# Bank-granular handoff of transposed rows from the tensor engine to the layer-norm statistics

A Trainium2 kernel in raw Bass, reviewed for correctness before it was run.

## The reference

~~~python
import numpy as np
import jax
import jax.numpy as jnp
def _softmax(x, axis=-1):
    return jax.nn.softmax(x, axis=axis)
def _gelu(x):
    return jax.nn.gelu(x, approximate=True)
def _silu(x):
    return jax.nn.silu(x)
def _sigmoid(x):
    return jax.nn.sigmoid(x)
def _layernorm(x, axis=-1, eps=1e-05):
    m = jnp.mean(x, axis=axis, keepdims=True)
    v = jnp.var(x, axis=axis, keepdims=True)
    return (x - m) / jnp.sqrt(v + eps)
def _scatter_add(tgt, idx, src, axis=0):
    return tgt.at[idx].add(src)
def _segment_sum(src, seg, n):
    return jax.ops.segment_sum(src, seg, n)
kernel_name = 'mk_adj_preln_d1_adj_r2_ef0f2d'
def setup_inputs(seed: int=0):
    np.random.seed(seed)
    _w = jnp.asarray
    def _rec_inputs():
        import jax
        import jax.numpy as jnp
        _gk = jax.random.key(seed)
        x = -0.0005207 + 1.001 * jax.random.normal(jax.random.fold_in(_gk, 1), (8192, 128), jnp.float32)
        _w = (1.0 + jnp.arange(8192, dtype=jnp.float32)) ** (-0.5)
        _w = _w / _w.mean()
        _pij = jnp.clip(0.000244141 * _w[:, None] * _w[None, :], 0.0, 1.0)
        _a = jax.random.uniform(jax.random.fold_in(_gk, 2), (8192, 8192)) < _pij
        _a = jnp.logical_or(_a, jnp.eye(8192, dtype=bool))
        _af = _a.astype(jnp.float32)
        _af = _af * jax.random.uniform(jax.random.fold_in(_gk, 3), (8192, 8192), jnp.float32, 0.05, 1)
        adj = _af
        return (x, adj)
    x, adj = _rec_inputs()
    def _L0_gnn_setup():
        import jax, jax.numpy as jnp
        import numpy as np
        ALPHA = 0.1
        N, F = (8192, 128)
        key = jax.random.key(seed)
        k1, k2, k3 = jax.random.split(key, 3)
        x = jax.random.normal(k1, (N, F), dtype=jnp.float32)
        adj = jax.random.uniform(k2, (N, N), dtype=jnp.float32)
        h = jax.random.normal(k3, (N, F), dtype=jnp.float32)
        return {'x': x, 'adj': adj, 'h': h}
    _L0_gnn_all = _L0_gnn_setup()
    _L0_gnn_in = {k: v for k, v in _L0_gnn_all.items() if k in ('h',)}
    del _L0_gnn_all
    return {'x': x, 'adj': adj, 'L0_gnn_h': _L0_gnn_in['h']}
def reference(x, adj, L0_gnn_h):
    import jax
    import jax.numpy as jnp
    def _L0_gnn_ref(x, adj, h):
        import jax, jax.numpy as jnp
        import numpy as np
        ALPHA = 0.1
        N, F = (8192, 128)
        return (1.0 - ALPHA) * (adj @ x) + ALPHA * h
    h = jnp.maximum(_layernorm(x, axis=-1), 0.0)
    x = x + _L0_gnn_ref(h, adj, L0_gnn_h)
    return x
_drawn_inputs = setup_inputs
def setup_inputs(seed=0):
    import zlib
    import numpy as np
    out = dict(_drawn_inputs(seed))
    spreads = {}
    factors = {}
    for name, (base, spread) in spreads.items():
        noise = np.random.default_rng([zlib.crc32(name.encode()), seed]).standard_normal(out[name].shape)
        drawn = base * np.exp(spread * noise) if base else spread * noise
        out[name] = jnp.asarray(drawn.astype(out[name].dtype))
    for name, factor in factors.items():
        out[name] = (out[name] * factor).astype(out[name].dtype)
    return out
~~~

## The kernel before

This version failed with a data race:

~~~text
PsumBankConflict: PSUM bank conflict (core 0): DVE READ(rows) and the earlier PE WRITE(rows) both use PSUM bank 2, partitions 0-31, and nothing orders them: the earlier instruction is PE instruction #4 and engine DVE is only synchronized with PE instructions through #1. Two engines may not access one 2048-byte PSUM bank within the same 32-partition quadrant at the same time, reads included and whether or not their bytes overlap (here partitions 0-127 on PE and 0-127 on DVE): the bank is one single-ported RAM per partition and the hardware does not arbitrate. On trn2 the NEFF runs to completion and NRT reports TRAINIUM_NC_ERROR_TYPE_PSUM_COLLISION (NRT_EXEC_COMPLETED_WITH_ERR, code 1004), a colliding read can return corrupted data and a colliding Activation or DVE write is mostly dropped; measured for every pairing of a PE write, an Activation read or write and a DVE read or write in one block, clean across quadrants and across banks. Order the two with a semaphore wait, or put them on different banks. (neuron-cc's scheduler fences such pairs, in a pass concourse does not run; Tile serializes the accesses to each PSUM bank.)
Prior Instruction I-292 :  PE Matmult out=[dt.float32@rows_set+384:[[2048, 128], [1, 128]]] in=[dt.float32@identity_set:[[128, 128], [1, 128]], dt.float32@x_sb_set+384:[[8192, 128], [1, 128]]] start_tensor_calc=True stop_tensor_calc=True is_transpose=True tile_size=(128, 128) tile_position=(0, 0)  update:S[rows_ready]++1
[cut]
~~~

~~~python
from contextlib import ExitStack
import concourse.bass as bass
from concourse import mybir
F32 = mybir.dt.float32
F32R = mybir.dt.float32r
ALU = mybir.AluOpType
ACT = mybir.ActivationFunctionType
ALPHA = 0.1
EPS = 1e-05
P = 128
BM = 512
TILES_U = 4
SPLIT = (3, 2)
TILES_G = TILES_U * len(SPLIT)
SPLIT_G = sum(SPLIT)
FEWER = {14:2}
FIRST = 12
LAST = 15
RING = 8
EARLY = 4
SLOTS = 2
HALF = 4096.0
BELOW = 1.0 - 2.0 ** -13
def gnn_layer(nc, adj_t, x_t, h_t, out_t):
    GROUPS, F = x_t.shape[0], x_t.shape[1]
    BLOCKS, UNITS = adj_t.shape[0], adj_t.shape[1]
    KT = GROUPS * TILES_G
    BT = BM // P
    LAPS = UNITS // RING
    assert F == P and UNITS * TILES_U == KT and BLOCKS * BT == KT and UNITS % RING == 0 and UNITS % len(SPLIT) == 0
    PARTS = [SPLIT[u % len(SPLIT)] for u in range(UNITS)]
    PART0 = [sum(PARTS[:u]) for u in range(UNITS)]
    NSPLIT = [FEWER.get(u, n) for u, n in enumerate(PARTS)]
    assert FIRST % SLOTS == 0
    def split_units(i, u):
        return i * UNITS + (u - FIRST)
    with ExitStack() as ctx:
        def sb(name, shape, dt=F32):
            return ctx.enter_context(nc.sbuf_tensor(name, shape, dt))
        def sem(name):
            return ctx.enter_context(nc.semaphore(name))
        x_sb = sb("x_sb", [P, KT, P])
        plain_h = sb("plain_h", [P, KT - sum(PARTS), F])
        h1_sb = sb("h1_sb", [P, sum(PARTS), F], F32R)
        h2_sb = sb("h2_sb", [P, sum(PARTS), F], F32R)
        e_sb = sb("e_sb", [P, sum(PARTS), F], F32R)
        adj_sb = sb("adj_sb", [P, RING, TILES_U, BM])
        early_h = sb("early_h", [P, EARLY * SPLIT_G, F])
        a1_sb = sb("a1_sb", [P, SLOTS, max(SPLIT), BM], F32R)
        a2_sb = sb("a2_sb", [P, SLOTS, max(SPLIT), BM], F32R)
        d_sb = sb("d_sb", [P, SLOTS, max(SPLIT), BM], F32R)
        base_sb = sb("base_sb", [P, BM])
        identity = sb("identity", [P, P])
        small_sb = sb("small_sb", [P, BM])
        out_sb = sb("out_sb", [P, BM])
        stats = sb("stats", [P, TILES_G, 6])
        mean2 = sb("mean2", [P, TILES_G])
        shift = sb("shift", [P, TILES_G])
        gap = sb("gap", [P, TILES_G])
        gap2 = sb("gap2", [P, TILES_G])
        spread = sb("spread", [P, TILES_G])
        within = sb("within", [P, TILES_G])
        var = sb("var", [P, TILES_G])
        std = sb("std", [P, TILES_G])
        rough = sb("rough", [P, TILES_G])
        square = sb("square", [P, TILES_G])
        error = sb("error", [P, TILES_G])
        rstd = sb("rstd", [P, TILES_G])
        large = ctx.enter_context(nc.psum_tensor("large", [P, BM], F32))
        small = ctx.enter_context(nc.psum_tensor("small", [P, BM], F32))
        rows = ctx.enter_context(nc.psum_tensor("rows", [P, 2 * TILES_G, F], F32))
        begin_loaded = sem("begin_loaded")
        x_loaded = [sem(f"x_loaded{g}") for g in range(GROUPS)]
        end_loaded = sem("end_loaded")
        adj_loaded = [sem(f"adj_loaded{j}") for j in range(RING)]
        rows_ready = sem("rows_ready")
        cleared = sem("cleared")
        identity_ready = sem("identity_ready")
        base_loaded = sem("base_loaded")
        unit_used = sem("unit_used")
        ln_step = sem("ln_step")
        var_ready = sem("var_ready")
        std_ready = sem("std_ready")
        rstd_ready = sem("rstd_ready")
        scale_ready = sem("scale_ready")
        h_ready = sem("h_ready")
        h1_ready = sem("h1_ready")
        e_ready = sem("e_ready")
        h_split = sem("h_split")
        a1_ready = sem("a1_ready")
        a2_ready = sem("a2_ready")
        d_ready = sem("d_ready")
        a1_free = sem("a1_free")
        small_ready = sem("small_ready")
        small_copied = sem("small_copied")
        large_copied = sem("large_copied")
        base_summed = sem("base_summed")
        partly_summed = sem("partly_summed")
        out_ready = sem("out_ready")
        stored = sem("stored")
        block = ctx.enter_context(nc.Block())
        @block.sync
        def _(sp):
            def load_x(g):
                sp.dma_start(x_sb[:, g * TILES_G:(g + 1) * TILES_G, :], x_t[g]).then_inc(x_loaded[g], 16)
            def load_unit(i, u):
                sp.dma_start(adj_sb[:, u % RING, :, :], adj_t[i, u]).then_inc(adj_loaded[u % RING], 16)
            def load_base(i):
                sp.dma_start(base_sb[:, :], h_t[i]).then_inc(base_loaded, 16)
            x_ahead = {0: [1], 1: [2, 3], 2: [4], 3: [5], 4: [6], 5: [7]}
            half = TILES_G // 2
            sp.dma_start(x_sb[:, 0:half, :], x_t[0, :, 0:half * P]).then_inc(begin_loaded, 16)
            sp.dma_start(x_sb[:, half:TILES_G, :], x_t[0, :, half * P:TILES_G * P]).then_inc(x_loaded[0], 16)
            for u in range(UNITS):
                if u >= RING:
                    sp.wait_ge(unit_used, u - RING + 1)
                load_unit(0, u)
                for g in x_ahead.get(u, []):
                    load_x(g)
            load_base(0)
            def load_block_unit(i, u):
                sp.wait_ge(unit_used, i * UNITS + (u - RING + 1))
                load_unit(i, u)
                if u == RING + 4:
                    sp.wait_ge(out_ready, i)
                    load_base(i)
            with sp.Fori(1, BLOCKS - 1) as i:
                for u in range(UNITS):
                    load_block_unit(i, u)
            for u in range(UNITS - 1):
                load_block_unit(BLOCKS - 1, u)
            sp.wait_ge(unit_used, BLOCKS * UNITS - RING)
            half = TILES_U // 2
            for at, loaded in ((0, adj_loaded[(UNITS - 1) % RING]), (half, end_loaded)):
                sp.dma_start(adj_sb[:, (UNITS - 1) % RING, at:at + half, :],
                             adj_t[BLOCKS - 1, UNITS - 1, :, at:at + half, :]).then_inc(loaded, 16)
        @block.gpsimd
        def _(pool):
            nc.gpsimd.memset(identity[:, :], 0.0).then_inc(cleared, 1)
            pool.wait_ge(cleared, 1)
            nc.gpsimd.affine_select(out=identity[:, :], in_=identity[:, :], compare_op=ALU.not_equal, fill=1.0,
                                    base=0, pattern=[[-1, P]], channel_multiplier=1).then_inc(identity_ready, 1)
            for g in range(GROUPS):
                pool.wait_ge(e_ready, g + 1)
                part = e_sb[:, g * SPLIT_G:(g + 1) * SPLIT_G, :]
                nc.gpsimd.tensor_scalar(part, part.bitcast(F32), HALF, 1.0, ALU.mult, ALU.mult).then_inc(h_split, 1)
        @block.tensor
        def _(pe):
            def turn(g):
                pe.wait_ge(begin_loaded if g == 0 else x_loaded[g], 16)
                if g >= 2:
                    pe.wait_ge(h_ready, (g - 1) * TILES_G)
                for k in range(TILES_G):
                    if g == 0 and k == TILES_G // 2:
                        pe.wait_ge(x_loaded[0], 16)
                    nc.tensor.transpose(rows[:, g % 2 * TILES_G + k, :], x_sb[:, g * TILES_G + k, :],
                                        identity[:, :]).then_inc(rows_ready, 1)
            def stationary(u, k):
                if k >= PARTS[u]:
                    return plain_h[:, u * TILES_U - PART0[u] + k - PARTS[u], :]
                return early_h[:, PART0[u] % (EARLY * SPLIT_G) + k, :]
            def split_products(i, u, first, last):
                s, n, count = u % SLOTS, NSPLIT[u], split_units(i, u) + 1
                if first and not isinstance(i, int):
                    pe.wait_ge(small_copied, i)
                pe.wait_ge(a1_ready, count)
                for k in range(n):
                    nc.tensor.matmul(small[:, :], h1_sb[:, PART0[u] + k, :], a1_sb[:, s, k, :],
                                     start=(first and k == 0), stop=False)
                pe.wait_ge(a2_ready, count)
                for k in range(n):
                    mm = nc.tensor.matmul(small[:, :], h2_sb[:, PART0[u] + k, :], a2_sb[:, s, k, :],
                                          start=False, stop=(last and k == n - 1))
                if last:
                    mm.then_inc(small_ready, 1)
                if first and not isinstance(i, int):
                    pe.wait_ge(large_copied, i)
                pe.wait_ge(d_ready, count)
                for k in range(n):
                    mm = nc.tensor.matmul(large[:, :], e_sb[:, PART0[u] + k, :], d_sb[:, s, k, :],
                                          start=(u == 0 and k == 0), stop=False)
                    if k == 0:
                        mm.then_inc(a1_free, 1)
                return mm
            def plain_products(i, u, k0, k1=TILES_U):
                for k in range(k0, k1):
                    mm = nc.tensor.matmul(large[:, :], stationary(u, k), adj_sb[:, u % RING, k, :],
                                          start=(u == 0 and k == 0), stop=(u == UNITS - 1 and k == TILES_U - 1))
                return mm
            def mixed_unit(i, u, first, last):
                loaded = (adj_loaded[u % RING], i * (16 * LAPS) + 16 * (u // RING + 1))
                if first or last:
                    split_products(i, u, first, last)
                    pe.wait_ge(*loaded)
                    mm = plain_products(i, u, NSPLIT[u])
                else:
                    pe.wait_ge(*loaded)
                    plain_products(i, u, NSPLIT[u])
                    mm = split_products(i, u, first, last)
                mm.then_inc(unit_used, 1)
            pe.wait_ge(identity_ready, 1)
            turn(0)
            turn(1)
            for u in range(UNITS):
                if 2 <= u + 1 < GROUPS:
                    turn(u + 1)
                if u < FIRST:
                    pe.wait_ge(adj_loaded[u % RING], 16 * (u // RING + 1))
                    for k in range(TILES_U):
                        pe.wait_ge(h_ready, u * TILES_U + k + 1)
                        mm = plain_products(0, u, k, k + 1)
                    mm.then_inc(unit_used, 1)
                else:
                    if u % len(SPLIT) == 0:
                        pe.wait_ge(h_split, u // len(SPLIT) + 1)
                    mixed_unit(0, u, u == FIRST, u == UNITS - 1)
            with pe.Fori(1, BLOCKS - 1) as i:
                for u in range(UNITS):
                    mixed_unit(i, u, u == 0, u == UNITS - 1)
            pe.wait_ge(small_copied, BLOCKS - 1)
            pe.wait_ge(large_copied, BLOCKS - 1)
            for u in range(LAST):
                mixed_unit(BLOCKS - 1, u, u == 0, u == LAST - 1)
            for u in range(LAST, UNITS):
                pe.wait_ge(adj_loaded[u % RING], (BLOCKS - 1) * (16 * LAPS) + 16 * (u // RING + 1))
                if u < UNITS - 1:
                    plain_products(BLOCKS - 1, u, 0).then_inc(unit_used, 1)
            plain_products(BLOCKS - 1, UNITS - 1, 0, TILES_U // 2)
            pe.wait_ge(end_loaded, 16)
            plain_products(BLOCKS - 1, UNITS - 1, TILES_U // 2).then_inc(unit_used, 1)
        @block.scalar
        def _(act):
            def deviation(g):
                act.wait_ge(var_ready, g + 1)
                nc.scalar.activation(std[:, :], var[:, :], ACT.Sqrt).then_inc(std_ready, 1)
            def normalise(g):
                act.wait_ge(scale_ready, g + 1)
                for k in range(TILES_G):
                    j, t = k // TILES_U, k % TILES_U
                    if t < SPLIT[j]:
                        tile = early_h[:, bass.ds(g % EARLY * SPLIT_G + sum(SPLIT[:j]) + t, 1), :]
                    else:
                        at = j * TILES_U - sum(SPLIT[:j + 1]) + t
                        tile = plain_h[:, bass.ds(g * (TILES_G - SPLIT_G) + at, 1), :]
                    nc.scalar.activation(tile, rows[:, bass.ds(g % 2 * TILES_G + k, 1), :], ACT.Relu,
                                         scale=rstd[:, k:k + 1], bias=shift[:, k:k + 1]).then_inc(h_ready, 1)
            def leading_h(g):
                act.wait_ge(h_ready, g * TILES_G + TILES_G)
                nc.scalar.activation(h1_sb[:, bass.ds(g * SPLIT_G, SPLIT_G), :],
                                     early_h[:, bass.ds(g % EARLY * SPLIT_G, SPLIT_G), :], ACT.Copy,
                                     scale=BELOW / HALF).then_inc(h1_ready, 1)
            deviation(0)
            normalise(0)
            with act.Fori(1, EARLY) as g:
                deviation(g)
                leading_h(g - 1)
                normalise(g)
            with act.Fori(EARLY, GROUPS) as g:
                deviation(g)
                leading_h(g - 1)
                act.wait_ge(unit_used, (g - EARLY + 1) * len(SPLIT))
                normalise(g)
            leading_h(GROUPS - 1)
            def copy_small(i):
                act.wait_ge(small_ready, i)
                nc.scalar.activation(small_sb[:, :], small[:, :], ACT.Copy,
                                     scale=(1.0 - ALPHA) * (HALF + 1.0)).then_inc(small_copied, 1)
            def copy_large(i):
                act.wait_ge(unit_used, i * UNITS)
                nc.scalar.activation(out_sb[:, :], large[:, :], ACT.Copy,
                                     scale=1.0 - ALPHA).then_inc(large_copied, 1)
            def store(i):
                act.wait_ge(out_ready, i)
                act.dma_start(out_t[i - 1], out_sb[:, :]).then_inc(stored, 16)
            def leading_part(i, u):
                s, n = u % SLOTS, NSPLIT[u]
                act.wait_ge(adj_loaded[u % RING], i * (16 * LAPS) + 16 * (u // RING + 1))
                act.wait_ge(a1_free, split_units(i, u) + 1)
                nc.scalar.activation(a1_sb[:, s, 0:n, :], adj_sb[:, u % RING, 0:n, :],
                                     ACT.Copy, scale=BELOW).then_inc(a1_ready, 1)
            def rest(i, u):
                if u == 0:
                    copy_small(i)
                if u == 1:
                    copy_large(i)
                if u == 8:
                    store(i)
                if u == UNITS - 1:
                    act.wait_ge(stored, i * 16)
            for u in range(FIRST, UNITS):
                leading_part(0, u)
            with act.Fori(1, BLOCKS - 1) as i:
                for u in range(UNITS):
                    leading_part(i, u)
                    rest(i, u)
            for u in range(UNITS):
                if u < LAST:
                    leading_part(BLOCKS - 1, u)
                rest(BLOCKS - 1, u)
            copy_small(BLOCKS)
            store(BLOCKS)
            act.wait_ge(stored, 16 * BLOCKS)
        @block.vector
        def _(dve):
            dve.sem_inc(a1_free, SLOTS)
            def normalisation(g):
                STEPS = 6
                for k in range(TILES_G):
                    dve.wait_ge(rows_ready, g * TILES_G + (k + 1))
                    last = nc.vector.bn_stats(stats[:, k, :], rows[:, bass.ds(g % 2 * TILES_G + k, 1), :])
                last.then_inc(ln_step, 1)
                dve.wait_ge(ln_step, g * STEPS + 1)
                nc.vector.tensor_tensor(gap[:, :], stats[:, :, 1], stats[:, :, 4], ALU.subtract)
                nc.vector.tensor_tensor(spread[:, :], stats[:, :, 2], stats[:, :, 5], ALU.add)
                nc.vector.tensor_tensor(mean2[:, :], stats[:, :, 1], stats[:, :, 4],
                                        ALU.add).then_inc(ln_step, 1)
                dve.wait_ge(ln_step, g * STEPS + 2)
                nc.vector.tensor_scalar(within[:, :], spread[:, :], 1.0 / F, EPS, ALU.mult, ALU.add)
                nc.vector.scalar_tensor_tensor(gap2[:, :], gap[:, :], 0.25, gap[:, :],
                                               ALU.mult, ALU.mult).then_inc(ln_step, 1)
                dve.wait_ge(ln_step, g * STEPS + 3)
                nc.vector.tensor_tensor(var[:, :], within[:, :], gap2[:, :], ALU.add).then_inc(var_ready, 1)
                dve.wait_ge(std_ready, g + 1)
                nc.vector.reciprocal(rough[:, :], std[:, :]).then_inc(ln_step, 1)
                dve.wait_ge(ln_step, g * STEPS + 4)
                nc.vector.tensor_tensor(square[:, :], rough[:, :], rough[:, :], ALU.mult).then_inc(ln_step, 1)
                dve.wait_ge(ln_step, g * STEPS + 5)
                nc.vector.scalar_tensor_tensor(error[:, :], square[:, :], -0.5, var[:, :],
                                               ALU.mult, ALU.mult).then_inc(ln_step, 1)
                dve.wait_ge(ln_step, g * STEPS + 6)
                if not isinstance(g, int):
                    dve.wait_ge(h_ready, g * TILES_G)
                nc.vector.scalar_tensor_tensor(rstd[:, :], error[:, :], 1.5, rough[:, :],
                                               ALU.add, ALU.mult).then_inc(rstd_ready, 1)
                dve.wait_ge(rstd_ready, g + 1)
                nc.vector.scalar_tensor_tensor(shift[:, :], mean2[:, :], -0.5, rstd[:, :],
                                               ALU.mult, ALU.mult).then_inc(scale_ready, 1)
            def trailing_h(g):
                dve.wait_ge(h1_ready, g + 1)
                part = bass.ds(g * SPLIT_G, SPLIT_G)
                h1 = h1_sb[:, part, :].bitcast(F32)
                h = early_h[:, bass.ds(g % EARLY * SPLIT_G, SPLIT_G), :]
                nc.vector.scalar_tensor_tensor(h2_sb[:, part, :], h1, -HALF, h, ALU.mult, ALU.add)
                nc.vector.scalar_tensor_tensor(e_sb[:, part, :], h1, -(HALF + 1.0), h,
                                               ALU.mult, ALU.add).then_inc(e_ready, 1)
            normalisation(0)
            with dve.Fori(1, GROUPS) as g:
                normalisation(g)
                trailing_h(g - 1)
            trailing_h(GROUPS - 1)
            def base(i):
                dve.wait_ge(base_loaded, i * 16 + 16)
                nc.vector.scalar_tensor_tensor(base_sb[:, :], base_sb[:, :], ALPHA, x_sb[:, bass.ds(i * BT, BT), :],
                                               ALU.mult, ALU.add).then_inc(base_summed, 1)
            def finish(i, at_end=False):
                dve.wait_ge(base_summed, i)
                dve.wait_ge(small_copied, i)
                nc.vector.tensor_tensor(base_sb[:, :], base_sb[:, :], small_sb[:, :],
                                        ALU.add).then_inc(partly_summed, 1)
                dve.wait_ge(partly_summed, i)
                if at_end:
                    dve.wait_ge(unit_used, BLOCKS * UNITS)
                    nc.vector.scalar_tensor_tensor(out_sb[:, :], large[:, :], 1.0 - ALPHA, base_sb[:, :],
                                                   ALU.mult, ALU.add).then_inc(out_ready, 1)
                    return
                dve.wait_ge(large_copied, i)
                nc.vector.tensor_tensor(out_sb[:, :], out_sb[:, :], base_sb[:, :],
                                        ALU.add).then_inc(out_ready, 1)
            def trailing_parts(i, u):
                s, n, count = u % SLOTS, NSPLIT[u], split_units(i, u) + 1
                a = adj_sb[:, u % RING, 0:n, :]
                a1 = a1_sb[:, s, 0:n, :].bitcast(F32)
                dve.wait_ge(a1_ready, count)
                if not (isinstance(i, int) and i == 0 and u < FIRST + SLOTS):
                    dve.wait_ge(unit_used, i * UNITS + (u - SLOTS + 1))
                nc.vector.tensor_tensor(a2_sb[:, s, 0:n, :], a, a1, ALU.subtract).then_inc(a2_ready, 1)
                nc.vector.scalar_tensor_tensor(d_sb[:, s, 0:n, :], a1, 1.0 + 1.0 / HALF, a,
                                               ALU.mult, ALU.subtract).then_inc(d_ready, 1)
            for u in range(FIRST, UNITS):
                trailing_parts(0, u)
            base(0)
            with dve.Fori(1, BLOCKS - 1) as i:
                for u in range(UNITS):
                    trailing_parts(i, u)
                    if u == 2:
                        finish(i)
                    if u == 12:
                        base(i)
            for u in range(LAST):
                trailing_parts(BLOCKS - 1, u)
                if u == 2:
                    finish(BLOCKS - 1)
                if u == 12:
                    base(BLOCKS - 1)
            finish(BLOCKS, at_end=True)
def kernel(x, adj, L0_gnn_h):
    import numpy as np
    import concourse.bacc as bacc
    from concourse.bass_utils import run_bass_kernel_spmd
    x, adj, h = (np.asarray(a) for a in (x, adj, L0_gnn_h))
    N, F = x.shape
    blocks, units = N // BM, N // (P * TILES_U)
    def transposed(a, rows):
        return np.ascontiguousarray(a.reshape(-1, rows, F).transpose(0, 2, 1))
    arrays = {
        "adj_t": np.ascontiguousarray(adj.reshape(blocks, BM, units, TILES_U, P).transpose(0, 2, 4, 3, 1)),
        "x_t": transposed(x, TILES_G * P),
        "h_t": transposed(h, BM),
    }
    nc = bacc.Bacc("TRN2", target_bir_lowering=False, num_devices=1,
                   dynamic_dma_scratch_size=1024)
    args = [nc.dram_tensor(name, a.shape, F32, kind="ExternalInput").ap() for name, a in arrays.items()]
    out = nc.dram_tensor("out_t", (blocks, F, BM), F32, kind="ExternalOutput").ap()
    gnn_layer(nc, *args, out)
    r = run_bass_kernel_spmd(nc, [arrays], core_ids=[0])
    return np.ascontiguousarray(r.results[0]["out_t"].transpose(0, 2, 1).reshape(N, F))
~~~

## The change

The kernel transposes each group of eight x tiles into PSUM tensor `rows`, takes layer-norm statistics there on the Vector engine, and normalises from there on the Scalar engine. The change signals `rows_ready` once per four transposes, which is one 2 KiB bank, instead of once per tile. The Vector engine waits once per bank before its four `bn_stats`. It then reads one bank while the tensor engine fills the next.

~~~diff
--- before.py
+++ after.py
@@ -152,10 +152,12 @@
                     pe.wait_ge(h_ready, (g - 1) * TILES_G)
                 for k in range(TILES_G):
                     if g == 0 and k == TILES_G // 2:
                         pe.wait_ge(x_loaded[0], 16)
-                    nc.tensor.transpose(rows[:, g % 2 * TILES_G + k, :], x_sb[:, g * TILES_G + k, :],
-                                        identity[:, :]).then_inc(rows_ready, 1)
+                    mm = nc.tensor.transpose(rows[:, g % 2 * TILES_G + k, :], x_sb[:, g * TILES_G + k, :],
+                                             identity[:, :])
+                    if k % BT == BT - 1:
+                        mm.then_inc(rows_ready, 1)
             def stationary(u, k):
                 if k >= PARTS[u]:
                     return plain_h[:, u * TILES_U - PART0[u] + k - PARTS[u], :]
                 return early_h[:, PART0[u] % (EARLY * SPLIT_G) + k, :]
@@ -305,9 +307,10 @@
             dve.sem_inc(a1_free, SLOTS)
             def normalisation(g):
                 STEPS = 6
                 for k in range(TILES_G):
-                    dve.wait_ge(rows_ready, g * TILES_G + (k + 1))
+                    if k % BT == 0:
+                        dve.wait_ge(rows_ready, g * (TILES_G // BT) + (k // BT + 1))
                     last = nc.vector.bn_stats(stats[:, k, :], rows[:, bass.ds(g % 2 * TILES_G + k, 1), :])
                 last.then_inc(ln_step, 1)
                 dve.wait_ge(ln_step, g * STEPS + 1)
                 nc.vector.tensor_tensor(gap[:, :], stats[:, :, 1], stats[:, :, 4], ALU.subtract)
~~~

## The check

The check is the build for the chip, then a run in the instruction-level simulator with its race detector on. The run must end, and the outputs must be finite and agree with the reference within bounds. The ways it can end:

A. it passes
B. a data race: two accesses to the same memory (SBUF, PSUM or DRAM) that nothing orders, a PSUM bank conflict among them
C. a semaphore race: a wait that different increments can meet, or an increment or clear that is not ordered with a wait and can change what the wait sees
D. deadlock or hang: instructions wait on each other for ever, whether the build finds the cycle, the simulator stops, or the run times out
E. NaN or inf turns up in an output or on the way
F. wrong values: finite, but they differ from the reference by more than the check allows
G. a read of memory that was never written or still holds another tile's data, or an access out of bounds
H. the build refuses the kernel: no space, an operand or instruction that the hardware rules do not allow, or a check of the builder such as low-precision accumulation
I. the chip stops the program with an error

## The review, before the run

**Bank layout.** `large` fills bank 0 and `small` bank 1. `rows` is 16 tiles of 512 bytes per partition, so it fills banks 2 to 5, and the old report confirms that it starts at bank 2. Group `g` uses tiles `g % 2 * TILES_G + k`. Even groups sit on banks 2 and 3, odd groups on 4 and 5, and each run of `BT` = 4 tiles is exactly one bank.

**PE writes against DVE reads within a group.** The increment is under `if k % BT == BT - 1`, on the fourth transpose of a bank. PE matmuls complete in order, so it covers the other three. DVE waits at k = 0 and k = 4 for `g * (TILES_G // BT) + (k // BT + 1)`, that is 2g+1 and 2g+2. PE makes two increments per `turn`, 16 over eight groups, and the last wait is for 16. No other code waits on `rows_ready`. While DVE reads the first bank, PE's remaining writes of that group can only be on the second.

**Bank reuse.** `turn(g)` waits `h_ready, (g - 1) * TILES_G`, so all ACT reads of group g-2 are finished. ACT read only after `scale_ready`, which follows all `bn_stats` of that group. ACT on group g and DVE on group g+1 are on different bank pairs. DVE cannot reach g+2 before PE has passed that wait.

**`small` and `large`.**
- PE's next write to `small` waits `small_copied`, and the next to `large` waits `large_copied`. Before the last block both are waited for explicitly.
- ACT reads after `small_ready` and `unit_used`.
- The final DVE read of `large` waits `unit_used` 256. PE makes 16 × 16 increments.
- Each accumulation starts once: `large` at u = 0, k = 0, and `small` at the first split product.

**Statistics scratch.** `ln_step` receives six increments per group, matching waits +1 to +6. `rstd` and `shift` are rewritten only after `h_ready, g * TILES_G`. `std` and `var` alternate through `var_ready` and `std_ready`.

**`early_h` ring.** `normalise(g)` for g ≥ 4 waits `unit_used` (g-3)·2, so PE has finished group g-4. DVE's `trailing_h(g - 4)` precedes `normalisation(g)` in program order. Groups 4 to 7 stay resident. Unit 14's third tile (index 17) and unit 15's two tiles (18, 19) belong to group 7, so later plain products read live data.

**Split buffers.** `a1_free` begins at 2. Split unit c waits for c+1, so unit c-2 has reached its first `d` product. PE reaches that product only after `d_ready`, so DVE's reads of `a1` are covered too. DVE's initial `sem_inc` causally precedes every PE increment, so the two incrementers do not race. `a2` and `d` slots wait for `unit_used` through unit u-2.

**Loads and stores.**
- Each `adj_loaded` semaphore has one DMA in flight. Slot 7 ends at 496 + 16 = 512, and the second half of the last unit uses `end_loaded`.
- `base_sb` reloads after `out_ready` i.
- `out_sb` is rewritten after `stored`. The final DVE write inherits that order through `copy_small(BLOCKS)`, which follows ACT's wait for `stored` 240.

**Deadlock.** PE at u = 6 needs `h_ready` 48. That needs `normalise(5)`, which needs `unit_used` 4, already reached. `normalise(7)` needs 8 and does not block units 6 and 7. At block edges `copy_large(i)` precedes `leading_part(i, 2)`, the first to need the new block's `a1_free`. No cycle was found.

**Numerics.** With p = HALF·h1, e = HALF·h2 − p and d = a1/HALF − a2, the expression (HALF+1)(h1·a1 + h2·a2) + e·d expands to (p+h2)(a1+a2) = h·a. Mean, variance and the Newton step are correct. The change alters no arithmetic, and all slices read are written.

**Least trusted place.** The earlier run stopped at a DVE read of `rows`, with PE instruction #4 as the earlier access, so that run showed nothing about the long split pipeline: the `a1_free` handshake and the reduced-precision split. The counts above close on paper. The float32r rounding cannot be fully checked from the text.

Chances: A 0.87, B 0.05, C 0.02, D 0.02, E 0.005, F 0.02, G 0.005, H 0.01, I 0.0.

Forecast: A

## The result

The version passed the check.

## Why

The earlier run decides what the fault was. Its report sets a DVE read of `rows` against a PE write at `rows_set+384`, both on bank 2, with DVE synchronized only through PE instruction #1. Offset 384 is tile 3 of `rows` (3 × 128). DVE had been released after one transpose while PE was still writing tiles of the same 2 KiB bank. The bytes did not overlap, but the report says that overlap does not matter.

**The handoff.** The unit of synchronization is now the bank. `if k % BT == BT - 1:` puts the increment on the fourth transpose, and `dve.wait_ge(rows_ready, g * (TILES_G // BT) + (k // BT + 1))` waits for it. For group 0 the waits are 1 and 2, and for group 7 they are 15 and 16. PE makes two increments per `turn`, 16 in all. Matmuls complete in program order, so one increment covers four tiles.

Three slips would have broken this. None was run.
- Without the `+ 1`, DVE would start one bank early and meet PE's writes again.
- With the old per-tile wait kept, DVE would wait for 5 at k = 4 of group 0. PE would stop after four increments, at its first `h_ready` wait for unit 0, and both would hang.
- `BT` is `BM // P`, the number of output tiles per block, and equals the four tiles of a bank only while `BM` is 512. With `BM` = 256 it would be 2, and two tiles of one bank would again be written while two others were read.

**Alignment.** `large` and `small` take one bank each, and the old report puts the start of `rows` on bank 2. Each four-tile run therefore covers one whole bank. A start in mid-bank would have made every run straddle two.

**Reuse of the bank pairs.** Groups g and g+2 share banks. `pe.wait_ge(h_ready, (g - 1) * TILES_G)` holds `turn(g)` until ACT has read all of group g-2. ACT began those reads only after `scale_ready`, which follows that group's statistics, so DVE's reads are covered as well. Waiting for one group fewer would let PE overwrite rows that ACT still reads.

**ACT against DVE.** ACT normalises group g while DVE may take statistics of g+1. `g % 2 * TILES_G` puts them on different pairs: banks 2 and 3 against 4 and 5.

**The rest of the pipeline.** These lines did not change, and the earlier report says nothing about them. The passing run found no race or hang there. The `a1_free` handshake starts at 2 from `dve.sem_inc(a1_free, SLOTS)`, and PE returns a slot only after `d_ready`, so DVE has finished with `a1` by then. In the numbers, (HALF+1)(h1·a1 + h2·a2) + e·d expands to (HALF·h1 + h2)(a1 + a2), which is h·a.

**Not settled.** The result gives no error size, so the distance from the bounds is unknown. It gives no time either, so the cost of waiting per bank is unknown.

## On a chip

The PSUM page of the Trainium skill says that two engines that access one bank and quadrant at the same time collide on silicon, and the code now orders every such pair, so a collision is not expected there. How closely the simulator's float32r rounding in the three-product split matches the chip's is open, because nothing shown measures it.

## The review in hindsight

The forecast was right. The deciding step was laying `rows` out in banks: "`rows` is 16 tiles of 512 bytes per partition, so it fills banks 2 to 5", and then "each run of `BT` = 4 tiles is exactly one bank". The start on bank 2 was confirmed from the old report and not assumed.

The review then counted both sides, two increments per `turn` against waits 2g+1 and 2g+2 with a last wait for 16. That closed two ways in which the change could fail: a conflict inside a bank and a wait that is never met. It also followed the shared banks past the changed lines, to the `h_ready` wait in `turn` and to ACT's reads, where a second conflict on `rows` could have been hiding.

It rightly noted that the earlier run said nothing about the split pipeline, and it checked that part by counts. It named the `a1_free` handshake and the reduced-precision split as least trusted, and gave its largest remaining chance, 0.05, to a data race and 0.02 to wrong values; the run met neither.

## What to carry to other kernels

When one engine fills PSUM while another reads it, hand over whole 2 KiB banks, and order the reuse of a bank after its readers too. A semaphore per tile is too fine when several tiles share a bank and a 32-partition quadrant and the writer goes on filling it, even if no byte overlaps. When increments become coarser, recount both sides over every trip, since the waits must change by the same factor. Check also that the tile run starts on a bank edge and that its length is tied to the bank size and not to a constant that happens to match.
